# A change to a kernel

A Trainium2 kernel in raw Bass. Each change is traced through the code before it is run; then its result is given, and at the end why.

## The inputs

From the reference program:

~~~python
kernel_name = 'mk_decoder_preln_d2_seqx_r8_45b320'
~~~

The reference program's inputs, by name, type and shape:

~~~text
x: float32 [1, 1024, 128]
ctx_768: float32 [1, 6404, 96]
mask_BxS_bf1: bool [1, 1024]
mask_BxS2_bf1: bool [1, 6404]
L0_attn_norm_w: float32 [128]
L0_attn_in_proj_w: float32 [512, 128]
L0_attn_conv_w: float32 [256, 4]
L0_attn_conv_b: float32 [256]
L0_attn_x_proj_w: float32 [40, 256]
L0_attn_dt_proj_w: float32 [256, 8]
L0_attn_dt_proj_b: float32 [256]
L0_attn_A_log: float32 [256, 16]
L0_attn_D: float32 [256]
L0_attn_out_proj_w: float32 [128, 256]
L0_xattn_Wq: float32 [128, 128]
L0_xattn_bq: float32 [128]
L0_xattn_Wk: float32 [96, 128]
L0_xattn_bk: float32 [128]
L0_xattn_Wv: float32 [96, 128]
L0_xattn_bv: float32 [128]
L0_ffn_gate_w: float32 [128, 8]
L0_ffn_gate_b: float32 [8]
L0_ffn_expert_w: float32 [8, 128, 128]
L0_ffn_expert_b: float32 [8, 128]
L1_attn_WQ: float32 [128, 128]
L1_attn_WK: float32 [128, 128]
L1_attn_WV: float32 [128, 128]
L1_xattn_Wq: float32 [128, 128]
L1_xattn_Wk: float32 [96, 128]
L1_xattn_Wv: float32 [96, 128]
L1_xattn_W_film_in: float32 [128, 256]
L1_xattn_b_film_in: float32 [256]
L1_xattn_W_film_out: float32 [128, 256]
L1_xattn_b_film_out: float32 [256]
L1_xattn_g_norm_in: float32 [128]
L1_xattn_b_norm_in: float32 [128]
L1_xattn_g_norm_out: float32 [128]
L1_xattn_b_norm_out: float32 [128]
L1_xattn_g_ffn: float32 [128]
L1_xattn_b_ffn: float32 [128]
L1_xattn_W1: float32 [128, 512]
L1_xattn_b1: float32 [512]
L1_xattn_W2: float32 [512, 128]
L1_xattn_b2: float32 [128]
L1_xattn_log_dt: float32 [128]
L1_xattn_A_re: float32 [128, 64]
L1_xattn_A_im: float32 [128, 64]
L1_xattn_C_re: float32 [128, 64]
L1_xattn_C_im: float32 [128, 64]
L1_xattn_D_skip: float32 [128]
L1_xattn_mod_gate: float32 []
L1_ffn_ln1_w: float32 [128]
L1_ffn_ln2_w: float32 [128]
L1_ffn_Wq: float32 [128, 128]
L1_ffn_bq: float32 [128]
L1_ffn_Wk: float32 [128, 32]
L1_ffn_bk: float32 [32]
L1_ffn_Wv: float32 [128, 32]
L1_ffn_bv: float32 [32]
L1_ffn_qn_w: float32 [8]
L1_ffn_kn_w: float32 [8]
L1_ffn_Wg: float32 [8, 8]
L1_ffn_bg: float32 [8]
L1_ffn_Wo: float32 [128, 128]
L1_ffn_bo: float32 [128]
L1_ffn_Wr: float32 [128, 8]
L1_ffn_br: float32 [8]
L1_ffn_W1: float32 [8, 128, 512]
L1_ffn_b1: float32 [8, 512]
L1_ffn_W2: float32 [8, 256, 128]
L1_ffn_b2: float32 [8, 128]
~~~

## The kernel

This version passes the check below. Parts that the changes do not touch are left out, as marked.

~~~python
import itertools
from contextlib import ExitStack
import numpy as np
import concourse.bass as bass
from concourse import mybir
ALU = mybir.AluOpType
ACT = mybir.ActivationFunctionType
# ... lines 8 to 13 stand in the diff
D = 128
NT = S // P
S2 = 6404
DC = 96
HALF = 512
LN_EPS = 1e-5
# ... lines 20 to 24 left out
class Memory:
# ... lines 26 to 28 left out
    def sb(self, name, shape, dt=F32):
        return self.ctx.enter_context(self.nc.sbuf_tensor(f"{self.name}_{name}", shape, dt))
    def sem(self, name):
        handle = self.nc.alloc_semaphore(f"{self.name}_{name}")
        self.used.append(handle)
        return handle
def chained(eng, sem):
    count = [0]
    def link(ins):
        count[0] += 1
        ins.then_inc(sem, 1)
        eng.wait_ge(sem, count[0])
# ... lines 41 to 44 left out
def normalise(dve, link, x, stats, mv, rstd, var_ready, root_ready, xn, ready, second_eps=None,
              second=None):
# ... lines 47 to 75 left out
def mamba(nc, g, t, m):
    DI, NS, DR = 2 * D, 16, D // 16
    NC = DI // P
    TAPS = 4
    ps = g["psum"]
# ... lines 81 to 101 left out
    hT = m.sb("hT", [P, S + TAPS - 1])
# ... lines 103 to 111 left out
    rest = m.sb("rest", [BC3, S])
    hi = m.sb("hi", [BC3, S], BF16)
# ... lines 114 to 124 left out
    h_ready, xn_ready, hT_psum, hT_ready, raw_done, tap_done, z_done, xi_copied, z_ready, conv_done, xi_ready = (
        m.sem(n) for n in ("h_ready", "xn_ready", "hT_psum", "hT_ready", "raw_done", "tap_done", "z_done",
                           "xi_copied", "z_ready", "conv_done", "xi_ready"))
    taps_ready, bc_done, dt_copied, bc_read, split_ready, dt_done, abs_ready, relu_ready = (
        m.sem(n) for n in ("taps_ready", "bc_done", "dt_copied", "bc_read", "split_ready", "dt_done", "abs_ready",
                           "relu_ready"))
    soft_ready, delta_ready, du_ready, x_added = (
        m.sem(n) for n in ("soft_ready", "delta_ready", "du_ready", "x_added"))
    b_bcast, c_bcast, b_copied, decay_ready, drive_ready, scanned, read_ready, summed = (
        m.sem(n) for n in ("b_bcast", "c_bcast", "b_copied", "decay_ready", "drive_ready",
                           "scanned", "read_ready", "summed"))
# ... lines 136 to 285 left out
            transpose_tiles(pe, h, g["ident"][:], ps, h_ready, hT_psum)
# ... lines 287 to 436 left out
    k["rows"] = m.sb("s4d_rows", [P, HALF])
    k["ident"] = g["ident"]
    k["sem"] = {n: m.sem(f"s4d_{n}") for n in (
        "loaded", "dt_ready", "parts_ready", "small_ready", "small_done", "j_ready", "j_done",
        "left_ready", "i_ready", "sin_done", "grown", "decayed", "powers", "zeroed", "k_rows", "rows_copied",
        "k_psum", "k_ready")}
# ... lines 443 to 445 left out
    loaded = k["sem"]["loaded"]
# ... lines 447 to 453 left out
    sem = k["sem"]
# ... lines 455 to 471 left out
    link(dve.scalar_tensor_tensor(out=k["grow"][:], in0=k["tanh"][:], scalar=2.0, in1=k["tmp"][:],
                                  op0=ALU.mult, op1=ALU.mult))
    cos_b, sin_b, sin_half = k["angle"][:, 0, :], k["angle"][:, 1, :], k["angle"][:, 2, :]
    tt(k["er"][:], k["grow"][:], cos_b, ALU.mult)
    link(dve.scalar_tensor_tensor(out=k["tmp"][:], in0=sin_half, scalar=-2.0, in1=sin_half,
                                  op0=ALU.mult, op1=ALU.mult))
    tt(k["er"][:], k["er"][:], k["tmp"][:], ALU.add)
    link(dve.scalar_tensor_tensor(out=k["ei"][:], in0=k["grow"][:], scalar=1.0, in1=sin_b,
                                  op0=ALU.add, op1=ALU.mult))
# ... lines 481 to 544 left out
    sem = k["sem"]
# ... lines 546 to 555 left out
    sem = k["sem"]
# ... lines 557 to 579 left out
    sem = k["sem"]
# ... lines 581 to 583 left out
    act.activation(k["rows"][:], bank, ACT.Copy).then_inc(sem["rows_copied"], 1)
def s4d_copy_kernel(act, k, bank, r):
    sem = k["sem"]
# ... lines 587 to 590 left out
    sem = k["sem"]
# ... lines 592 to 600 left out
        last = pe.matmul(bank[32 * (c % 4):32 * (c % 4) + NT, slot * P:(slot + 1) * P], k["left"][:, d, :],
                         k["i_angle"][:, q % RING_Q, c, :], start=True, stop=True,
                         tile_position=(0, 32 * (c % 4)))
    last.then_inc(sem["k_rows"], 1)
def s4d_turn(pe, k, bank, r):
    sem = k["sem"]
# ... lines 607 to 610 left out
        last = pe.transpose(bank[:, slot * P:(slot + 1) * P], k["rows"][:, slot * P:(slot + 1) * P],
                            k["ident"][:])
    last.then_inc(sem["k_psum"], 1)
KT = -(-S2 // P)
K_LAST = S2 - (KT - 1) * P
# ... lines 616 to 628 left out
            "rest": m.sb("film_rest", [P, KEY_RESTS, CHUNK]),
            "hi": m.sb("film_hi", [P, KEY_PARTS, CHUNK], BF16),
            "mid": m.sb("film_mid", [P, KEY_PARTS, CHUNK], BF16),
            "low": m.sb("film_low", [P, KEY_PARTS, CHUNK], BF16),
            "stored": [m.sem(f"film_stored_{r}") for r in range(KEY_PARTS)],
            "sem": {n: m.sem(f"film_{n}") for n in sems}}
# ... lines 635 to 637 left out
                 ).then_inc(f["sem"]["mask_loaded"], 16)
def film_key_store(sp, g, f):
    sem = f["sem"]
# ... lines 641 to 655 left out
    sem = f["sem"]
# ... lines 657 to 660 left out
        pe.wait_ge(sem["rest_ready"], u)
    for b in range(0, w, HALF):
        cols = min(HALF, w - b)
        last = pe.matmul(banks[:, b // HALF, 0:cols], f["w"][:], ctx_T[0:DC, c + b:c + b + cols],
                         start=True, stop=True)
    last.then_inc(sem["psum"], 1)
def film_key_scalar(act, f, wide):
    sem = f["sem"]
    def middle(u):
        w = UNITS[u][1]
        act.wait_ge(sem["rest_ready"], u + 1)
# ... lines 672 to 675 left out
        act.wait_ge(sem["psum"], u + 1)
        film_key_slot(act, f, u)
        act.activation(f["hi"][:, u % KEY_PARTS, 0:w], wide[:, 0:w], ACT.Copy).then_inc(sem["hi_ready"], 1)
        middle(u)
def film_key_vector(dve, f, wide, u):
    sem = f["sem"]
# ... lines 682 to 685 left out
    dve.tensor_tensor(f["rest"][:, u % KEY_RESTS, 0:w], wide[:, 0:w], f["hi"][:, u % KEY_PARTS, 0:w],
                      ALU.subtract).then_inc(sem["rest_ready"], 1)
def film_key_pool(pool, f):
    sem = f["sem"]
# ... lines 690 to 711 left out
NH, DH = 4, 32
def cross_attention(nc, g, t, m):
    CA = DC + 1
    ps = g["psum"]
# ... lines 716 to 735 left out
    chain_dve, chain_pool = m.sem("chain_dve"), m.sem("chain_pool")
    var_ready, root_ready, xn_ready, xT_psum, xT_ready = (
        m.sem(n) for n in ("var_ready", "root_ready", "xn_ready", "xT_psum", "xT_ready"))
    q_done, q_ready, qc_done, qc_ready, score_done, max_read, top_ready = (
        m.sem(n) for n in ("q_done", "q_ready", "qc_done", "qc_ready", "score_done", "max_read",
                           "top_ready"))
    shift_done, shift_ready, prob_psum, prob_ready, pv_done, sum_ready, out_done = (
        m.sem(n) for n in ("shift_done", "shift_ready", "prob_psum", "prob_ready", "pv_done",
                           "sum_ready", "out_done"))
# ... lines 745 to 755 left out
    def pair(n):
        return ps[:, n:n + 2, :].rearrange("p b n -> p (b n)")
# ... lines 758 to 807 left out
            transpose_tiles(pe, xn, g["ident"][:], ps, xn_ready, xT_psum)
# ... lines 809 to 906 left out
def threshold_experts(nc, g, t, m):
    NE = 8
    THRESHOLD = 0.1
    ps = g["psum"]
# ... lines 911 to 914 left out
    logits = m.sb("logits", [P, NT, NE])
# ... lines 916 to 921 left out
    kept = m.sb("kept", [P, NT, NE])
    best = m.sb("best", [P, NT])
# ... lines 924 to 929 left out
    kept_ready, kT_psum, kT_ready, bias_done = (
        m.sem(n) for n in ("kept_ready", "kT_psum", "kT_ready", "bias_done"))
    loaded, chain_dve = m.sem("loaded"), m.sem("chain_dve")
    var_ready, root_ready, xn_ready, xT_psum, xT_ready = (
        m.sem(n) for n in ("var_ready", "root_ready", "xn_ready", "xT_psum", "xT_ready"))
    gate_done, shifted, exp_ready, expert_done, scaled_ready = (
        m.sem(n) for n in ("gate_done", "shifted", "exp_ready", "expert_done", "scaled_ready"))
    first_added, mixed_ready, mixed_added, chain_pool = (
        m.sem(n) for n in ("first_added", "mixed_ready", "mixed_added", "chain_pool"))
    N_LOADS = 4
    def spread(v):
        return v.unsqueeze(2).to_broadcast([P, NT, NE])
# ... lines 942 to 996 left out
            transpose_tiles(pe, xn, g["ident"][:], ps, xn_ready, xT_psum)
# ... lines 998 to 1056 left out
def causal_attention(nc, g, t, m):
    SCALE = float(D) ** -0.5
    ps = g["psum"]
# ... lines 1060 to 1074 left out
    chain_dve = m.sem("chain_dve")
    var_ready, root_ready, xn_ready, xT_psum, xT_ready = (
        m.sem(n) for n in ("var_ready", "root_ready", "xn_ready", "xT_psum", "xT_ready"))
    q_done, k_done, v_done, q_ready, k_ready, v_ready = (
        m.sem(n) for n in ("q_done", "k_done", "v_done", "q_ready", "k_ready", "v_ready"))
    score_done, low_ready, exp_ready, pT_psum, pT_ready, out_done, added = (
        m.sem(n) for n in ("score_done", "low_ready", "exp_ready",
                           "pT_psum", "pT_ready", "out_done", "added"))
# ... lines 1083 to 1097 left out
            def finish(j):
                i = TILES[j]
                dve.wait_ge(exp_ready, j + 1)
                link(dve.reciprocal(share[:, i:i + 1], total[:, i:i + 1]))
                dve.wait_ge(out_done, j + 1)
                dve.scalar_tensor_tensor(out=g["x"][:, i, :], in0=ps[:, 6 + j % 2, 0:D],
                                         scalar=share[:, i:i + 1], in1=g["x"][:, i, :],
                                         op0=ALU.mult, op1=ALU.add).then_inc(added, 1)
# ... lines 1106 to 1122 left out
            transpose_tiles(pe, xn, g["ident"][:], ps, xn_ready, xT_psum)
# ... lines 1124 to 1148 left out
            def turn(j):
                n = TILES[j] + 1
                pe.wait_ge(exp_ready, j + 1)
                if j >= 1:
                    pe.wait_ge(pT_ready, j)
                for k in range(n):
                    last = pe.transpose(ps[:, 4 + k // 4, (k % 4) * P:(k % 4 + 1) * P],
                                        score[:, j % 2, k * P:(k + 1) * P], g["ident"][:])
                last.then_inc(pT_psum, 1)
# ... lines 1158 to 1210 left out
TOP = 32
# ... lines 1212 to 1219 left out
def film_context(nc, g, t, m):
    a = {"qa": m.sb("qa", [P, NH, S], BF16), "qb": m.sb("qb", [P, NH, S], BF16),
# ... lines 1222 to 1227 left out
         "q_rows": nc.dram_tensor("q_rows", (3, P, S), BF16).ap(), "other_tiles": m.sem("other_tiles"),
         "ffn_loaded": m.sem("ffn_loaded"),
         "w_vf_store": nc.dram_tensor("film_w_vf", (DC, 4 * D), F32).ap(),
         "kf_store": nc.dram_tensor("film_kf", (P, N_SLOT * 2 * D), F32).ap(),
         "u_store": nc.dram_tensor("film_u", (P, NT * D), F32).ap()}
# ... lines 1233 to 1592 left out
        def turn(n, part):
            if part == 0:
                pe.wait_ge(mean_ready, n + 1)
                if n >= 1:
                    pe.wait_ge(mT_ready, n)
            for b, r in tiles(PIECES[n % NCH][1])[2 * part:2 * part + 2]:
                last = pe.transpose(ps[0:r, 6, b:b + P], mean[:, n % MEANS, b:b + r], g["ident"][:])
            i, u = divmod(n, NCH)
            if part == 1 and u == NCH - 1 and i >= 1:
                last = pe.transpose(ps[0:DC, 6, 3 * P:4 * P], c_tok[:], g["ident"][:])
            if part == 1:
                last.then_inc(mT_psum, 1)
# ... lines 1605 to 1742 left out
NF = 2 * S
# ... lines 1744 to 1746 left out
N_SLOT, N_EVEN = len(SLOTS), 5
# ... lines 1748 to 2158 left out
def film_out_ffn(nc, g, t, m, a):
    HID = 4 * D
    NH_ = HID // P
    ps = g["psum"]
    w1, b1, w2, b2, g_ffn, b_ffn, gain, shift = (
        a["ffn"][n] for n in ("w1", "b1", "w2", "b2", "g_ffn", "b_ffn", "gain", "shift"))
    warm = m.sb("warm", [P, 1])
    xt = m.sb("xt", [P, NT, D])
    h = m.sb("h", [P, NT, D])
    hT = m.sb("hT", [P, S])
    act_T = m.sb("act_T", [P, NH_, S])
# ... lines 2170 to 2173 left out
    chain_dve, h_ready, hT_psum, hT_ready, u_done, act_ready, out_done, normed = (
# ... lines 2175 to 2179 left out
    def tiles(v):
        return v.unsqueeze(1).to_broadcast([P, NT, D])
    with nc.Block() as block:
        @block.vector
        def _(dve):
# ... lines 2185 to 2191 left out
            for n in range(2):
                rows = slice(4 * n, 4 * n + 4)
# ... lines 2194 to 2202 left out
        def _(act):
            root(act, norm[0]["rstd"], 1, var_ready[0], root_ready[0])
            act.activation(warm[:], b_ffn, ACT.Gelu)
            for n in range(2):
                act.wait_ge(hT_psum, 4 * (n + 1))
                act.activation(hT[:, n * HALF:(n + 1) * HALF], ps[:, n, :], ACT.Identity,
                               scale=g_ffn[:, 0:1], bias=b_ffn[:, 0:1]).then_inc(hT_ready, 1)
            for unit in range(2 * NH_):
                n, q = divmod(unit, NH_)
                act.wait_ge(u_done, unit + 1)
                act.activation(act_T[:, q, n * HALF:(n + 1) * HALF], u_bank(unit), ACT.Gelu,
                               bias=b1[:, q:q + 1]).then_inc(act_ready, 1)
            root(act, norm[1]["rstd"], 1, var_ready[1], root_ready[1])
        @block.tensor
        def _(pe):
            transpose_tiles(pe, h, g["ident"][:], ps, h_ready, hT_psum)
            for unit in range(2 * NH_):
                n, q = divmod(unit, NH_)
                if q == 0:
                    pe.wait_ge(hT_ready, n + 1)
                if unit >= U_BANKS:
                    pe.wait_ge(act_ready, unit - U_BANKS + 1)
                pe.matmul(u_bank(unit), w1[:, q * P:(q + 1) * P], hT[:, n * HALF:(n + 1) * HALF], start=True,
                          stop=True).then_inc(u_done, 1)
            for n in range(2):
                pe.wait_ge(act_ready, NH_ * (n + 1))
                for i in range(4 * n, 4 * n + 4):
                    for q in range(NH_):
                        last = pe.matmul(ps[:, 6 + n, (i % 4) * D:(i % 4 + 1) * D], act_T[:, q, i * P:(i + 1) * P],
                                         w2[:, q, :], start=q == 0, stop=q == NH_ - 1)
                last.then_inc(out_done, 1)
HQ, HKV, HD = 16, 4, 8
HQK = HQ + HKV
PARTS9 = 9 * HD
# ... lines 2237 to 2249 stand in the diff
        a["split"] = mm.sb("split", [P, NT, HQK, SPLIT], BF16)
        a["v"] = mm.sb("v", [P, NT, HKV, OUT])
        for name in ("ident", "above", "below"):
            a[name] = mm.sb(name, [P, P], BF16)
        with ExitStack() as inner:
            gqa_project(nc, g, t, Memory(nc, inner, "gqa_project"), a)
# ... lines 2256 to 2262 left out
def gqa_project(nc, g, t, m, a):
    ps = g["psum"]
    WQKV = (HQ + 2 * HKV) * HD
    w, bias = m.sb("w", [P, WQKV]), m.sb("bias", [P, WQKV])
    ln_w = m.sb("ln_w", [P, 1])
    cos, sin = m.sb("cos", [P, NT, HD // 2]), m.sb("sin", [P, NT, HD // 2])
    qn_w, kn_w = m.sb("qn_w", [P, HD]), m.sb("kn_w", [P, HD])
    stats, mv, rstd = m.sb("stats", [P, NT, 6]), m.sb("mv", [P, NT, 2]), m.sb("rstd", [P, NT, 2])
    h, hT = m.sb("h", [P, NT, D]), m.sb("hT", [P, S])
    qkv = m.sb("qkv", [P, NT, HQ + 2 * HKV, HD])
    turned = m.sb("turned", [P, NT, HQK, HD])
    half = m.sb("half", [P, 2, NT, HQK, HD // 2])
    square = m.sb("square", [P, NT * HQK, HD])
    scale = m.sb("scale", [P, NT * HQK])
    eps = m.sb("eps", [P, 1])
    part = m.sb("part", [P, 3, NT, HQK, HD], BF16)
    rest = m.sb("rest", [P, NT, HQK, HD])
    loaded, chain_dve, var_ready, root_ready, h_ready, hT_psum, hT_ready = (
        m.sem(n) for n in ("loaded", "chain_dve", "var_ready", "root_ready", "h_ready", "hT_psum", "hT_ready"))
    qkv_done, qkv_ready, turned_ready, square_ready, scale_ready, weighted, part_ready = (
        m.sem(n) for n in ("qkv_done", "qkv_ready", "turned_ready", "square_ready", "scale_ready", "weighted",
# ... lines 2284 to 2288 left out
    with nc.Block() as block:
        @block.sync
        def _(sp):
            for dst, src in ((w[:], t["L1_Wqkv"]), (bias[:], t["L1_bqkv"].to_broadcast([P, WQKV])),
                             (ln_w[:], t["L1_ffn_ln1_w"].unsqueeze(1)),
                             (cos[:], t["rope_cos"].rearrange("(i p) c -> p i c", p=P)),
                             (sin[:], t["rope_sin"].rearrange("(i p) c -> p i c", p=P)),
                             (qn_w[:], t["L1_ffn_qn_w"].unsqueeze(0).to_broadcast([P, HD])),
# ... lines 2297 to 2314 stand in the diff
                             t["L1_ffn_Wg"]).then_inc(a["prefetched"], 16)
        @block.vector
        def _(dve):
            link = chained(dve, chain_dve)
            link(dve.memset(eps[:], 1e-6))
            normalise(dve, link, g["x"], stats, mv, rstd, var_ready, root_ready, a["xn"], h_ready,
                      1e-6, h)
            HH = HD // 2
            dve.wait_ge(loaded, 16 * N_LOADS)
            for n in range(2):
                half_rows = slice(4 * n, 4 * n + 4)
                for b in range(2 * n, 2 * n + 2):
                    dve.wait_ge(qkv_done, 2 * (b + 1))
                    dve.tensor_tensor(qkv[:, 2 * b:2 * b + 2].rearrange("p i h c -> p i (h c)"),
                                      ps[:, 4 + b, 0:2 * WQKV].rearrange("p (i n) -> p i n", i=2),
                                      bias[:].unsqueeze(1).to_broadcast([P, 2, WQKV]), ALU.add).then_inc(qkv_ready, 1)
                dve.wait_ge(qkv_ready, 2 * (n + 1))
                x1 = qkv[:, half_rows, 0:HQK, 0:HH]
# ... lines 2333 to 2341 left out
                rows = turned[:, half_rows]
# ... lines 2343 to 2345 left out
            dve.reduce_sum(scale[:], square[:], AX).then_inc(square_ready, 1)
            dve.wait_ge(scale_ready, 1)
# ... lines 2348 to 2350 left out
            dve.tensor_copy(part[:, 0], turned[:]).then_inc(part_ready, 1)
            dve.wait_ge(part_ready, 1)
            link(dve.tensor_tensor(rest[:], turned[:], part[:, 0], ALU.subtract))
            dve.tensor_copy(part[:, 1], rest[:]).then_inc(part_ready, 1)
            dve.wait_ge(part_ready, 2)
            dve.tensor_tensor(part[:, 2], rest[:], part[:, 1], ALU.subtract).then_inc(part_ready, 1)
# ... lines 2357 to 2389 left out
        def _(act):
            root(act, rstd, 2, var_ready, root_ready)
            act.wait_ge(loaded, 16 * N_LOADS)
            for n in range(2):
                act.wait_ge(hT_psum, 4 * (n + 1))
                act.activation(hT[:, n * HALF:(n + 1) * HALF], ps[:, n, :], ACT.Copy,
                               scale=ln_w[:, 0:1]).then_inc(hT_ready, 1)
# ... lines 2397 to 2411 left out
def gqa_attend(nc, g, t, m, a):
    SCALE = float(HD) ** -0.5
    ps = g["psum"]
    split = a["split"]
    ident, above, below = a["ident"], a["above"], a["below"]
# ... lines 2417 to 2420 left out
    rest = m.sb("rest", [P, 2, NT])
    prob = m.sb("prob", [P, 2, NT, S])
    chain_dve = m.sem("chain_dve")
# ... lines 2424 to 2428 left out
    def pair(n, cols):
        return ps[:, n:n + 2, :].rearrange("p b n -> p (b n)")[:, 0:cols]
# ... lines 2431 to 2433 left out
    def pieces(h, k):
        def count(k):
            return -(-(S - k * P) // HALF)
        first = h * sum(map(count, range(NT))) + sum(map(count, range(k)))
# ... lines 2438 to 2445 left out
    with nc.Block() as block:
        @block.tensor
        def _(pe):
            def turn(head, rows, done, bank=turned_bank):
                for i in range(NT):
                    last = pe.transpose(bank[0:rows, i * P:(i + 1) * P], split[:, i, head, 0:rows],
                                        ident[:])
                last.then_inc(done, 1)
# ... lines 2454 to 2523 left out
        def _(dve):
# ... lines 2525 to 2527 left out
            for step in range(STEPS + 1):
                h, k = divmod(step - OUT_LAG - NT, NT)
                if k == 0 and 0 <= h < HQ:
                    dve.wait_ge(pv_done, h + 1)
                    rows = a["stack"][64 * (h % 2):64 * (h % 2) + 64, h // 2, :]
# ... lines 2533 to 2549 left out
        def _(act):
# ... lines 2551 to 2557 left out
            for step in range(STEPS):
# ... lines 2559 to 2566 left out
                if 0 <= h < HQ:
                    if h >= 2 and k == 0:
                        act.wait_ge(pv_done, h - 1)
                    for n, q, w in pieces(h, k):
                        act.wait_ge(prob_psum, n + 1)
                        act.activation(prob[:, h % 2, k, q:q + w], ps[:, 4 + n % 2, 0:w], ACT.Exp,
                                       scale=SCALE).then_inc(prob_ready, 1)
def gqa_output(nc, g, t, m, a):
# ... lines 2575 to 2577 left out
    chain_dve, oT_psum, oT_ready, gate_done, gate_ready, gT_ready, out_done = (
# ... lines 2579 to 2582 left out
    turned, o_ready = m.sem("turned"), m.sem("o_ready")
    with nc.Block() as block:
        @block.tensor
        def _(pe):
# ... lines 2587 to 2591 left out
            pe.wait_ge(o_ready, HQ)
            for i in range(NT):
                pe.transpose(ps[:, i // 4, (i % 4) * P:(i % 4 + 1) * P], o[:, i, :],
                             g["ident"][:]).then_inc(oT_psum, 1)
            pe.wait_ge(a["prefetched"], 16 * N_PREFETCH)
            for n in range(2):
                pe.wait_ge(oT_ready, n + 1)
                pe.matmul(ps[:, 2 + n, :], w_g[:], oT[:, n * HALF:(n + 1) * HALF], start=True,
                          stop=True).then_inc(gate_done, 1)
# ... lines 2601 to 2605 left out
        def _(act):
            for n in range(2):
                act.wait_ge(oT_psum, 4 * (n + 1))
                act.activation(oT[:, n * HALF:(n + 1) * HALF], ps[:, n, :], ACT.Copy).then_inc(oT_ready, 1)
            for n in range(2):
                act.wait_ge(gate_done, n + 1)
                act.activation(gate_T[:, n * HALF:(n + 1) * HALF], ps[:, 2 + n, :], ACT.Sigmoid,
                               bias=b_g[:, 0:1]).then_inc(gate_ready, 1)
        @block.vector
        def _(dve):
            link = chained(dve, chain_dve)
            for k in range(HQ // 2):
                dve.wait_ge(turned, k + 1)
# ... lines 2619 to 2627 left out
            dve.wait_ge(o_ready, HQ)
            dve.wait_ge(a["prefetched"], 16 * N_PREFETCH)
            link(dve.tensor_tensor(a["xn"][:], a["xn"][:], b_o[:].unsqueeze(1).to_broadcast([P, NT, D]), ALU.add))
            for n in range(2):
                cols = slice(n * HALF, (n + 1) * HALF)
                dve.wait_ge(oT_ready, n + 1)
                dve.wait_ge(gate_ready, n + 1)
                dve.tensor_tensor(gT[:, cols], oT[:, cols], gate_T[:, cols], ALU.mult).then_inc(gT_ready, 1)
            for n in range(2):
                rows = slice(4 * n, 4 * n + 4)
                dve.wait_ge(out_done, 4 * (n + 1))
                dve.tensor_tensor(a["xn"][:, rows, :], a["xn"][:, rows, :],
                                  ps[:, 6 + n, :].rearrange("p (i d) -> p i d", d=D), ALU.add)
# ... lines 2641 to 2669 stand in the diff
            link = chained(dve, chain_dve)
            for i in range(NT):
                last = dve.bn_stats(stats[:, i, :], x1[:, i, :])
            link(last)
            for i in range(NT):
                last = dve.bn_aggr(mv[:, i, :], stats[:, i, :])
            link(last)
            link(dve.tensor_tensor(scale[:], mv[:, :, 0], mv[:, :, 0], ALU.mult))
            dve.scalar_tensor_tensor(out=scale[:], in0=scale[:], scalar=1e-6, in1=mv[:, :, 1],
                                     op0=ALU.add, op1=ALU.add).then_inc(scale_sq, 1)
            dve.wait_ge(scale_ready, 1)
            link(dve.reciprocal(scale[:], scale[:]))
# ... lines 2682 to 2749 stand in the diff
            act.activation(scale[:], scale[:], ACT.Sqrt).then_inc(scale_ready, 1)
            for n in range(2):
# ... lines 2752 to 2822 stand in the diff
    k = np.array(SLOTS)[None, :, None] + NR * np.arange(P)[None, None, :]
    turns = 2.0 * np.pi * (np.arange(P)[:, None, None] * k % NF) / NF
    ahead = np.stack([np.cos(turns), np.sin(turns), -np.sin(turns)], 2).astype(np.float32)
# ... lines 2826 to 2832 stand in the diff
            "above_diagonal": above, "ident": np.eye(P, dtype=np.float32), "onehot3": onehot3}
def laid_out(a):
    w = {k: v for k, v in a.items() if k.startswith("L")}
    w["x"] = a["x"].reshape(S, D)
    w["ctx"] = a["ctx_768"].reshape(S2, DC)
# ... lines 2838 to 2852 left out
    w["text_mask"] = a["mask_BxS_bf1"].reshape(S).view(np.uint8)
    for n in ("A_re", "A_im", "C_re", "C_im"):
        w[f"s4d_{n.lower()}"] = np.tile(a[f"L1_xattn_{n}"].T, (2, 1))
    w["mod_gate"] = a["L1_xattn_mod_gate"].reshape(1, 1)
    w["L1_b1_T"] = a["L1_xattn_b1"].reshape(4, P).T
# ... lines 2858 to 2864 stand in the diff
def decoder(nc, t):
    g = {}
    with ExitStack() as whole:
        g["psum"] = whole.enter_context(nc.psum_tensor("psum", [P, 8, HALF], F32))
        g["x"] = whole.enter_context(nc.sbuf_tensor("residual", [P, NT, D], F32))
        g["ident"] = whole.enter_context(nc.sbuf_tensor("ident", [P, P], F32))
        g["ones"] = whole.enter_context(nc.sbuf_tensor("ones", [1, HALF], F32))
# ... lines 2872 to 2877 stand in the diff
        g["ctx_T"] = first.enter_context(nc.sbuf_tensor("ctx_T", [DC + 1, S2], F32))
        Memory.used.clear()
        for part in PARTS:
            with ExitStack() as ctx:
                part(nc, g, t, Memory(nc, ctx, part.__name__))
# ... lines 2883 to 2916 left out
~~~

## The check

Each version is built for the chip and then run in the instruction-level simulator with its race detector on. The run must end, and the outputs must be finite and agree with the reference within bounds. A version can fail by a data race, a semaphore race, a deadlock, NaN or inf, wrong values, a read of memory that it has not written, or a refusal by the build. The simulator fills memory that was never written with NaN and refuses most reads of bytes that still belong to an earlier tile.

## Change 1, to the kernel above

~~~diff
--- before.py
+++ after.py
@@ -8,6 +8,8 @@
 F32 = mybir.dt.float32
 BF16 = mybir.dt.bfloat16
 U8 = mybir.dt.uint8
+I32 = mybir.dt.int32
+U32 = mybir.dt.uint32
 AX = mybir.AxisListType.X
 P = 128
 S = 1024
@@ -2237,13 +2239,21 @@
 SPLIT = PARTS9 + 3
 OUT = HD + 1
 NE, EH = 8, 256
-N_PREFETCH = 11 + HQ
+N_PREFETCH = 10 + HQ
+NTE = NT + NE - 1
+ROW = 2 * D + 4
+W1_AT, W2_AT, B1_AT, B2_AT, EW = 0, 2 * EH, 2 * EH + 2 * D, 2 * EH + 2 * D + 4, 2 * EH + 3 * D + 4
+PLAN = {"before": (0, P), "steps": (P, P + NT), "upto": (P + NT, P + NT + NE * NE),
+        "slots": (P + NT + NE * NE, P + NT + NE * NE + NTE)}
 def gqa_experts(nc, g, t, m):
     a = {"xn": m.sb("xn", [P, NT, D]), "stack": m.sb("stack", [P, HQ // 2, HALF])}
     a["weights"] = {n: m.sb(n, s) for n, s in (
         ("w_g", [P, D]), ("b_g", [P, 1]), ("w_o", [P, D]), ("b_o", [P, D]),
-        ("ln_w", [P, 1]), ("w_r", [P, NE]), ("b_r", [P, NE]), ("order", [P, NE]),
-        ("w1", [P, NE, 2 * EH]), ("b1", [P, NE, 4]), ("w2", [P, NE, 2, D]), ("b2", [NE, D]))}
+        ("ln_w", [P, 1]), ("w_r", [P, NE]), ("b_r", [P, NE]), ("order", [P, NE]))}
+    a["plan"] = m.sb("plan", [P, PLAN["slots"][1]])
+    a["ids"] = m.sb("ids", [P, NT], I32)
+    a["blank"] = m.sb("blank", [P, ROW])
+    a["blank_loaded"] = m.sem("blank_loaded")
     a["zeroed"], a["prefetched"] = m.sem("zeroed"), m.sem("prefetched")
     with ExitStack() as ctx:
         mm = Memory(nc, ctx, "gqa")
@@ -2297,18 +2307,18 @@
                              (kn_w[:], t["L1_ffn_kn_w"].unsqueeze(0).to_broadcast([P, HD])),
                              (masks_f[:, 0, :], t["above_diagonal"]), (masks_f[:, 1, :], t["below_diagonal"])):
                 sp.dma_start(dst, src).then_inc(loaded, 16)
+            sp.dma_start(a["blank"][:], t["blank_rows"]).then_inc(a["blank_loaded"], 16)
             wt = a["weights"]
             for dst, src in ((wt["b_g"][:], t["L1_bg_rep"].rearrange("o d -> d o")), (wt["w_o"][:], t["L1_ffn_Wo"]),
                              (wt["b_o"][:], broadcast_row("L1_ffn_bo", t)),
                              (wt["ln_w"][:], t["L1_ffn_ln2_w"].unsqueeze(1)),
                              (wt["w_r"][:], t["L1_ffn_Wr"]), (wt["b_r"][:], t["L1_ffn_br"].unsqueeze(0).to_broadcast([P, NE])),
                              (wt["order"][:], t["order"]),
-                             (wt["w1"][:], t["L1_ffn_W1"].rearrange("e p n -> p e n")),
-                             (wt["w2"][:], t["L1_ffn_W2"].rearrange("e (q p) d -> p e q d", p=P)),
-                             (wt["b2"][:], t["L1_ffn_b2"])):
+                             (a["plan"][:], t["dispatch_plan"]), (a["ids"][:], t["token_ids"])):
                 sp.dma_start(dst, src).then_inc(a["prefetched"], 16)
-            sp.dma_start(wt["b1"][:], t["L1_eb1_T"].rearrange("(e q p) -> p e q", e=NE, p=P),
-                         allow_slow_non_contiguous=True).then_inc(a["prefetched"], 16)
+            sp.wait_ge(a["blank_loaded"], 16)
+            sp.dma_start(g["slots"].rearrange("(k p) c -> p k c", p=P),
+                         a["blank"][:].unsqueeze(1).to_broadcast([P, NTE, ROW])).then_inc(a["prefetched"], 16)
             sp.wait_ge(a["zeroed"], 1)
             for h in range(HQ):
                 sp.dma_start(wt["w_g"][h * HD:(h + 1) * HD, h * HD:(h + 1) * HD],
@@ -2641,29 +2651,45 @@
 def top_expert(nc, g, t, m, a):
     ps = g["psum"]
     x1 = a["xn"]
-    ln_w, w_r, b_r, w1, b1, w2, b2, order = (
-        a["weights"][n] for n in ("ln_w", "w_r", "b_r", "w1", "b1", "w2", "b2", "order"))
+    ln_w, w_r, b_r, order = (a["weights"][n] for n in ("ln_w", "w_r", "b_r", "order"))
+    plan = {n: a["plan"][:, lo:hi] for n, (lo, hi) in PLAN.items()}
+    upto = plan["upto"].rearrange("p (e n) -> p e n", n=NE)
+    weights = m.sb("weights", [P, NTE, EW])
     stats, mv = m.sb("stats", [P, NT, 6]), m.sb("mv", [P, NT, 2])
     scale = m.sb("scale", [P, NT])
-    h, hT = m.sb("h", [P, NT, D]), m.sb("hT", [P, S])
+    rows, slot_rows = m.sb("rows", [P, NT, ROW]), m.sb("slot_rows", [P, NTE, ROW])
+    h, rest = rows[:, :, 0:D], rows[:, :, D:2 * D]
+    hT = m.sb("hT", [P, S])
+    ones = m.sb("ones", [P, P])
     best = m.sb("best", [P, NT])
-    rank = m.sb("rank", [P, NT, NE])
-    own = m.sb("own", [P, NT, NE])
-    logits = m.sb("logits", [P, NT, NE])
-    sig = m.sb("sig", [P, 2, S])
-    act_T = m.sb("act_T", [P, 2, 2, S])
-    kept = m.sb("kept", [P, 2, NT, D])
-    own_T = m.sb("own_T", [NE, S])
-    oT_psum, oT_ready, bias_done, bias_read, result, stored = (
-        m.sem(n) for n in ("oT_psum", "oT_ready", "bias_done", "bias_read", "result", "stored"))
-    CHOOSE_AT, BIAS_AT = 0, 2
-    chain_dve, scale_sq, scale_ready, h_ready, hT_psum, hT_ready, logit_done = (
-        m.sem(n) for n in ("chain_dve", "scale_sq", "scale_ready", "h_ready",
-                           "hT_psum", "hT_ready", "logit_done"))
-    u_done, sig_ready, act_ready, y_done, y_read, added, sum_ready = (
-        m.sem(n) for n in ("u_done", "sig_ready", "act_ready", "y_done", "y_read", "added", "sum_ready"))
-    def pair(n):
-        return ps[:, 2 * n:2 * n + 2, :].rearrange("p b n -> p (b n)")
+    rank, logits = m.sb("rank", [P, NT, NE]), m.sb("logits", [P, NT, NE])
+    own = m.sb("own", [P, NT + 1, NE])
+    more, upto_tiles = m.sb("more", [P, NE, NT]), m.sb("upto_tiles", [P, NE, NE])
+    tiles, ends, starts = m.sb("tiles", [P, NE]), m.sb("ends", [P, NE]), m.sb("starts", [P, NE])
+    place, place_f, place_u = m.sb("place", [P, NT, NE]), m.sb("place_f", [P, NT]), m.sb("place_u", [P, NT], U32)
+    past, owner_f = m.sb("past", [P, NTE, NE - 1]), m.sb("owner_f", [P, NTE])
+    owner = m.sb("owner", [P, NTE], I32)
+    warm = m.sb("warm", [P, 1])
+    slot_T, sig, act_T = m.sb("slot_T", [P, NTE, P]), m.sb("sig", [P, NTE, 2, P]), m.sb("act_T", [P, NTE, 2, P])
+    result = m.sb("result", [P, NTE, D])
+    chain_dve, scale_sq, scale_ready, h_ready, hT_psum, hT_ready, logit_done, consts_set, rest_ready, ids_set = (
+        m.sem(n) for n in ("chain_dve", "scale_sq", "scale_ready", "h_ready", "hT_psum", "hT_ready", "logit_done",
+                           "consts_set", "rest_ready", "ids_set"))
+    own_ready, counted, place_ready, owner_ready, scattered = (
+        m.sem(n) for n in ("own_ready", "counted", "place_ready", "owner_ready", "scattered"))
+    turn_done, turned, gate_done, value_done, sig_ready, act_ready, y_done, result_ready, stored = (
+        m.sem(n) for n in ("turn_done", "turned", "gate_done", "value_done", "sig_ready", "act_ready", "y_done",
+                           "result_ready", "stored"))
+    GROUPS = ((0, 2), (2, 6), (6, NTE))
+    weights_read = [m.sem(f"weights_read{k}") for k in range(NTE)]
+    group_read = [m.sem(f"group_read{n}") for n in range(len(GROUPS))]
+    COUNT_BANK, TURN_BANK, GATE_BANK, VALUE_BANK, SECOND_BANK = 7, 0, 2, 4, 6
+    def gate_out(k, q):
+        return ps[:, GATE_BANK + k % 2, q * P:(q + 1) * P]
+    def value_out(k, q):
+        return ps[:, VALUE_BANK + k % 2, q * P:(q + 1) * P]
+    def second_out(k):
+        return ps[:, SECOND_BANK + k % 2, 0:D]
     with nc.Block() as block:
         @block.vector
         def _(dve):
@@ -2682,68 +2708,77 @@
             for i in range(NT):
                 dve.tensor_scalar(h[:, i, :], x1[:, i, :], scale[:, i:i + 1], None,
                                   ALU.mult).then_inc(h_ready, 1)
-            link(dve.tensor_tensor(g["x"][:], g["x"][:], x1[:], ALU.add))
             def spread(v):
                 return v.unsqueeze(2).to_broadcast([P, NT, NE])
-            def choose():
-                dve.wait_ge(logit_done, 1)
-                link(dve.tensor_tensor(logits[:], ps[:, 6, 0:NT * NE].rearrange("p (i e) -> p i e", e=NE),
-                                       b_r[:].unsqueeze(1).to_broadcast([P, NT, NE]), ALU.add))
-                link(dve.reduce_max(best[:], logits[:], AX))
-                link(dve.tensor_tensor(rank[:], logits[:], spread(best[:]), ALU.is_equal))
-                link(dve.tensor_tensor(rank[:], rank[:], order[:].unsqueeze(1).to_broadcast([P, NT, NE]), ALU.mult))
-                link(dve.reduce_max(best[:], rank[:], AX))
-                dve.tensor_tensor(own[:], rank[:], spread(best[:]), ALU.is_equal).then_inc(sum_ready, 1)
-                dve.wait_ge(sum_ready, 1)
-            def add_bias():
-                dve.wait_ge(bias_done, 1)
-                dve.tensor_tensor(g["x"][:], g["x"][:], pair(3).rearrange("p (i d) -> p i d", d=D),
-                                  ALU.add).then_inc(bias_read, 1)
-            def keep(e):
-                dve.wait_ge(y_done, e + 1)
-                if e >= 2:
-                    dve.wait_ge(added, e - 1)
-                dve.tensor_tensor(kept[:, e % 2], pair(3).rearrange("p (i d) -> p i d", d=D),
-                                  own[:, :, e:e + 1].to_broadcast([P, NT, D]), ALU.mult).then_inc(y_read, 1)
-            for e in range(NE):
+            dve.wait_ge(logit_done, 1)
+            link(dve.tensor_tensor(logits[:], ps[:, 6, 0:NT * NE].rearrange("p (i e) -> p i e", e=NE),
+                                   b_r[:].unsqueeze(1).to_broadcast([P, NT, NE]), ALU.add))
+            link(dve.reduce_max(best[:], logits[:], AX))
+            link(dve.tensor_tensor(rank[:], logits[:], spread(best[:]), ALU.is_equal))
+            link(dve.tensor_tensor(rank[:], rank[:], order[:].unsqueeze(1).to_broadcast([P, NT, NE]), ALU.mult))
+            link(dve.reduce_max(best[:], rank[:], AX))
+            dve.wait_ge(consts_set, 2)
+            dve.tensor_tensor(own[:, 0:NT], rank[:], spread(best[:]), ALU.is_equal).then_inc(own_ready, 1)
+            dve.wait_ge(counted, 1)
+            before = ps[:, COUNT_BANK, 0:NT * NE].rearrange("p (i e) -> p i e", e=NE)
+            number = ps[:, COUNT_BANK, NT * NE:(NT + 1) * NE]
+            link(dve.tensor_tensor(more[:], number.unsqueeze(2).to_broadcast([P, NE, NT]),
+                                   plan["steps"].unsqueeze(1).to_broadcast([P, NE, NT]), ALU.is_gt))
+            link(dve.reduce_sum(tiles[:], more[:], AX))
+            link(dve.tensor_tensor(upto_tiles[:], tiles[:].unsqueeze(1).to_broadcast([P, NE, NE]), upto, ALU.mult))
+            link(dve.reduce_sum(ends[:], upto_tiles[:], AX))
+            link(dve.tensor_tensor(starts[:], ends[:], tiles[:], ALU.subtract))
+            link(dve.scalar_tensor_tensor(out=place[:], in0=starts[:].unsqueeze(1).to_broadcast([P, NT, NE]),
+                                          scalar=float(P), in1=before, op0=ALU.mult, op1=ALU.add))
+            dve.wait_ge(own_ready, 1)
+            link(dve.tensor_tensor(place[:], place[:], own[:, 0:NT], ALU.mult))
+            link(dve.reduce_sum(place_f[:], place[:], AX))
+            dve.tensor_copy(place_u[:], place_f[:]).then_inc(place_ready, 1)
+            link(dve.tensor_tensor(past[:], plan["slots"].unsqueeze(2).to_broadcast([P, NTE, NE - 1]),
+                                   ends[:, 0:NE - 1].unsqueeze(1).to_broadcast([P, NTE, NE - 1]), ALU.is_ge))
+            link(dve.reduce_sum(owner_f[:], past[:], AX))
+            dve.tensor_copy(owner[:], owner_f[:]).then_inc(owner_ready, 1)
+            def finish(k):
+                dve.wait_ge(y_done, k + 1)
+                dve.tensor_tensor(result[:, k, :], second_out(k), slot_rows[:, k, D:2 * D],
+                                  ALU.add).then_inc(result_ready, 1)
+            for k in range(NTE):
                 for q in range(2):
-                    n = 2 * e + q
-                    dve.wait_ge(u_done, 2 * n + 2)
-                    dve.wait_ge(sig_ready, n + 1)
-                    if e >= 2:
-                        dve.wait_ge(y_done, e - 1)
-                    dve.scalar_tensor_tensor(out=act_T[:, e % 2, q, :], in0=pair((2 * n + 1) % 3),
-                                             scalar=b1[:, e, q:q + 1], in1=sig[:, q, :],
-                                             op0=ALU.add, op1=ALU.mult).then_inc(act_ready, 1)
-                    if n == CHOOSE_AT:
-                        choose()
-                    if n == BIAS_AT:
-                        add_bias()
-                if e >= 1:
-                    keep(e - 1)
-            e = NE - 1
-            dve.wait_ge(y_done, e + 1)
-            dve.wait_ge(added, e)
-            for n in range(2):
-                rows = slice(4 * n, 4 * n + 4)
-                link(dve.tensor_tensor(kept[:, e % 2, rows], ps[:, 6 + n, :].rearrange("p (i d) -> p i d", d=D),
-                                       own[:, rows, e:e + 1].to_broadcast([P, 4, D]), ALU.mult))
-                dve.tensor_tensor(g["x"][:, rows], g["x"][:, rows], kept[:, e % 2, rows],
-                                  ALU.add).then_inc(result, 1)
+                    dve.wait_ge(value_done, k + 1)
+                    dve.wait_ge(sig_ready, 2 * k + q + 1)
+                    dve.scalar_tensor_tensor(out=act_T[:, k, q, :], in0=value_out(k, q), scalar=weights[:, k, B1_AT + q:B1_AT + q + 1],
+                                             in1=sig[:, k, q, :], op0=ALU.add, op1=ALU.mult).then_inc(act_ready, 1)
+                if k >= 1:
+                    finish(k - 1)
+            finish(NTE - 1)
         @block.sync
         def _(sp):
-            out = t["out"].rearrange("(i p) d -> p i d", p=P)
-            for n in range(2):
-                sp.wait_ge(result, n + 1)
-                sp.dma_start(out[:, 4 * n:4 * n + 4], g["x"][:, 4 * n:4 * n + 4]).then_inc(stored, 16)
-            sp.wait_ge(stored, 32)
+            sp.wait_ge(owner_ready, 1)
+            for k in range(NTE):
+                expert = sp.value_load(owner[0:1, k:k + 1], min_val=0, max_val=NE - 1)
+                sp.dma_start(weights[:, k, :], t["L1_expert_w"][bass.ds(expert, 1)].rearrange("o p n -> p (o n)")
+                             ).then_inc(weights_read[k], 16)
+            sp.wait_ge(stored, 16 * NTE)
         @block.gpsimd
         def _(pool):
-            pool.wait_ge(bias_read, 1)
-            for e in range(NE - 1):
-                pool.wait_ge(y_read, e + 1)
-                pool.tensor_tensor(g["x"][:], g["x"][:], kept[:, e % 2], ALU.add).then_inc(added, 1)
-                pool.wait_ge(added, e + 1)
+            pool.memset(ones[:], 1.0).then_inc(consts_set, 1)
+            pool.memset(own[:, NT, :], 0.0).then_inc(consts_set, 1)
+            pool.memset(rows[:, :, 2 * D:ROW], 0.0).then_inc(consts_set, 1)
+            pool.wait_ge(consts_set, 3)
+            pool.tensor_copy(rows[:, :, 2 * D:2 * D + 1].bitcast(I32), a["ids"][:].unsqueeze(2)).then_inc(ids_set, 1)
+            pool.tensor_tensor(rest, g["x"][:], x1[:], ALU.add).then_inc(rest_ready, 1)
+            pool.wait_ge(ids_set, 1)
+            pool.wait_ge(rest_ready, 1)
+            pool.wait_ge(h_ready, NT)
+            pool.wait_ge(place_ready, 1)
+            for i in range(NT):
+                pool.indirect_dma_start(g["slots"], bass.IndirectOffsetOnAxis(ap=place_u[:, i:i + 1], axis=0),
+                                        rows[:, i, :], None).then_inc(scattered, 16)
+            for k in range(NTE):
+                pool.wait_ge(result_ready, k + 1)
+                pool.indirect_dma_start(
+                    t["out"], bass.IndirectOffsetOnAxis(ap=slot_rows[:, k, 2 * D:2 * D + 1].bitcast(U32), axis=0),
+                    result[:, k, :], None, bounds_check=S - 1, oob_is_err=False).then_inc(stored, 16)
         @block.scalar
         def _(act):
             act.wait_ge(scale_sq, 1)
@@ -2752,71 +2787,79 @@
                 act.wait_ge(hT_psum, 4 * (n + 1))
                 act.activation(hT[:, n * HALF:(n + 1) * HALF], ps[:, n, :], ACT.Copy,
                                scale=ln_w[:, 0:1]).then_inc(hT_ready, 1)
-            for e in range(NE):
+            act.activation(warm[:], ln_w[:], ACT.Sigmoid)
+            act.wait_ge(scattered, 16 * NT)
+            for n, (lo, hi) in enumerate(GROUPS):
+                act.dma_start(slot_rows[:, lo:hi, :],
+                              g["slots"][lo * P:hi * P, :].rearrange("(k p) c -> p k c", p=P)
+                              ).then_inc(group_read[n], 16)
+            def copy_turned(k):
+                act.wait_ge(turn_done, k + 1)
+                act.activation(slot_T[:, k, :], ps[:, TURN_BANK + k % 2, 0:P], ACT.Copy,
+                               scale=ln_w[:, 0:1]).then_inc(turned, 1)
+            copy_turned(0)
+            for k in range(NTE):
+                if k + 1 < NTE:
+                    copy_turned(k + 1)
                 for q in range(2):
-                    n = 2 * e + q
-                    act.wait_ge(u_done, 2 * n + 1)
-                    if n >= 2:
-                        act.wait_ge(act_ready, n - 1)
-                    act.activation(sig[:, q, :], pair((2 * n) % 3), ACT.Sigmoid,
-                                   bias=b1[:, e, 2 + q:3 + q]).then_inc(sig_ready, 1)
-                    if n == CHOOSE_AT + 1:
-                        act.wait_ge(oT_psum, 1)
-                        act.activation(own_T[:], pair(3)[0:NE, :], ACT.Copy).then_inc(oT_ready, 1)
+                    act.wait_ge(gate_done, k + 1)
+                    act.activation(sig[:, k, q, :], gate_out(k, q), ACT.Sigmoid,
+                                   bias=weights[:, k, B1_AT + 2 + q:B1_AT + 3 + q]).then_inc(sig_ready, 1)
         @block.tensor
         def _(pe):
             transpose_tiles(pe, h, g["ident"][:], ps, h_ready, hT_psum)
-            def route():
-                for i in range(NT):
-                    last = pe.matmul(ps[:, 6, i * NE:(i + 1) * NE], hT[:, i * P:(i + 1) * P], w_r[:], start=True,
-                                     stop=True)
-                last.then_inc(logit_done, 1)
-            def turn_own():
-                pe.wait_ge(sum_ready, 1)
-                for i in range(NT):
-                    last = pe.transpose(ps[0:NE, 6 + i // 4, (i % 4) * P:(i % 4 + 1) * P], own[:, i, :],
-                                        g["ident"][:])
-                last.then_inc(oT_psum, 1)
-            def own_bias():
-                pe.wait_ge(oT_ready, 1)
-                for i in range(NT):
-                    last = pe.matmul(ps[:, 6 + i // 4, (i % 4) * D:(i % 4 + 1) * D],
-                                     own_T[:, i * P:(i + 1) * P], b2[:], start=True, stop=True)
-                last.then_inc(bias_done, 1)
             pe.wait_ge(hT_ready, 2)
-            def expert_out(e):
-                pe.wait_ge(act_ready, 2 * (e + 1))
-                if e >= 1:
-                    pe.wait_ge(y_read, e)
-                else:
-                    pe.wait_ge(bias_read, 1)
-                for i in range(NT):
-                    out = ps[:, 6 + i // 4, (i % 4) * D:(i % 4 + 1) * D]
+            for i in range(NT):
+                last = pe.matmul(ps[:, 6, i * NE:(i + 1) * NE], hT[:, i * P:(i + 1) * P], w_r[:], start=True,
+                                 stop=True)
+            last.then_inc(logit_done, 1)
+            pe.wait_ge(consts_set, 2)
+            pe.wait_ge(own_ready, 1)
+            pe.matmul(ps[:, COUNT_BANK, 0:(NT + 1) * NE], plan["before"], own[:].rearrange("p i e -> p (i e)"),
+                      start=True, stop=False)
+            for i in range(NT):
+                last = pe.matmul(ps[:, COUNT_BANK, (i + 1) * NE:(NT + 1) * NE], ones[:],
+                                 own[:, i:i + 1, :].to_broadcast([P, NT - i, NE]), start=False, stop=i == NT - 1)
+            last.then_inc(counted, 1)
+            def turn(k):
+                for n, (lo, _) in enumerate(GROUPS):
+                    if k == lo:
+                        pe.wait_ge(group_read[n], 16)
+                if k >= 2:
+                    pe.wait_ge(turned, k - 1)
+                pe.transpose(ps[:, TURN_BANK + k % 2, 0:P], slot_rows[:, k, 0:D],
+                             g["ident"][:]).then_inc(turn_done, 1)
+            def first_layer(k):
+                pe.wait_ge(turned, k + 1)
+                pe.wait_ge(weights_read[k], 16)
+                if k >= 2:
+                    pe.wait_ge(sig_ready, 2 * (k - 1))
+                    pe.wait_ge(act_ready, 2 * (k - 1))
+                for out, first, done in ((gate_out, 2, gate_done), (value_out, 0, value_done)):
                     for q in range(2):
-                        last = pe.matmul(out, act_T[:, e % 2, q, i * P:(i + 1) * P], w2[:, e, q, :],
-                                         start=q == 0, stop=q == 1)
+                        unit = first + q
+                        last = pe.matmul(out(k, q), weights[:, k, W1_AT + unit * P:W1_AT + (unit + 1) * P], slot_T[:, k, :],
+                                         start=True, stop=True)
+                    last.then_inc(done, 1)
+            def second_layer(k):
+                if k >= 2:
+                    pe.wait_ge(result_ready, k - 1)
+                pe.matmul(second_out(k), g["ones"][0:1, 0:P], weights[0:1, k, B2_AT:B2_AT + D],
+                          start=True, stop=False)
+                for q in range(2):
+                    pe.wait_ge(act_ready, 2 * k + q + 1)
+                    last = pe.matmul(second_out(k), act_T[:, k, q, :],
+                                     weights[:, k, W2_AT + q * D:W2_AT + (q + 1) * D], start=False, stop=q == 1)
                 last.then_inc(y_done, 1)
-            for e in range(NE):
-                for q in range(2):
-                    for k in (2 + q, q):
-                        n = 2 * (2 * e + q) + (k < 2)
-                        if n >= 3:
-                            pe.wait_ge(sig_ready, (n - 3) // 2 + 1)
-                            if (n - 3) % 2:
-                                pe.wait_ge(act_ready, (n - 3) // 2 + 1)
-                        for c in range(2):
-                            last = pe.matmul(ps[:, 2 * (n % 3) + c, :], w1[:, e, k * P:(k + 1) * P],
-                                             hT[:, c * HALF:(c + 1) * HALF], start=True, stop=True)
-                        last.then_inc(u_done, 1)
-                    if 2 * e + q == CHOOSE_AT:
-                        route()
-                    if 2 * e + q == CHOOSE_AT + 1:
-                        turn_own()
-                    if 2 * e + q == BIAS_AT:
-                        own_bias()
-                if e >= 1:
-                    expert_out(e - 1)
-            expert_out(NE - 1)
+            turn(0)
+            turn(1)
+            for k in range(NTE):
+                first_layer(k)
+                if k + 2 < NTE:
+                    turn(k + 2)
+                if k >= 1:
+                    second_layer(k - 1)
+            second_layer(NTE - 1)
 def shape_constants():
     onehot3 = np.tile(np.eye(32, dtype=np.float32), (3, 1))
     above = np.triu(np.full((P, P), NEG, np.float32), 1)
@@ -2826,7 +2869,14 @@
     index = np.concatenate([np.arange(P), P * np.arange(NT)]).astype(np.float32)
     quarter = np.where(np.arange(P) < P // 2, 0.25, 0.0).astype(np.float32).reshape(P, 1)
     freqs = np.outer(np.arange(S), 1.0 / 10000.0 ** (np.arange(0, HD, 2) / HD)).astype(np.float32)
-    return {"rope_cos": np.cos(freqs), "rope_sin": np.sin(freqs), "below_diagonal": above.T,
+    upto = np.tril(np.ones((8, 8))).reshape(-1)
+    plan = np.concatenate([np.triu(np.ones((P, P)), 1),
+                           np.tile(np.concatenate([P * np.arange(NT), upto, np.arange(NTE)]), (P, 1))], 1)
+    blank = np.zeros((P, ROW), np.int32)
+    blank[:, 2 * D] = 2 * S - 1
+    return {"dispatch_plan": plan.astype(np.float32), "blank_rows": blank.view(np.float32),
+            "token_ids": np.arange(S, dtype=np.int32).reshape(NT, P).T,
+            "rope_cos": np.cos(freqs), "rope_sin": np.sin(freqs), "below_diagonal": above.T,
             "order": np.tile(np.arange(8, 0, -1, dtype=np.float32), (P, 1)),
             "dft_ahead": ahead, "dft_back": ahead.transpose(3, 1, 2, 0),
             "s4d_index": np.tile(index, (P, 1)), "s4d_quarter": quarter,
@@ -2858,7 +2908,9 @@
     w["L1_Wqkv"] = np.concatenate([a[f"L1_ffn_W{k}"] for k in "qkv"], 1)
     w["L1_bqkv"] = np.concatenate([a[f"L1_ffn_b{k}"] for k in "qkv"]).reshape(1, -1)
     w["L1_bg_rep"] = np.tile(a["L1_ffn_bg"], HQ).reshape(1, -1)
-    w["L1_eb1_T"] = a["L1_ffn_b1"].reshape(-1)
+    w["L1_expert_w"] = np.concatenate([
+        a["L1_ffn_W1"], a["L1_ffn_W2"].reshape(NE, 2, P, D).transpose(0, 2, 1, 3).reshape(NE, P, 2 * D),
+        a["L1_ffn_b1"].reshape(NE, 4, P).transpose(0, 2, 1), np.repeat(a["L1_ffn_b2"][:, None, :], P, 1)], 2)
     w.update(shape_constants())
     return w
 PARTS = [mamba, cross_attention, threshold_experts, causal_attention, film_context, gqa_experts]
@@ -2872,6 +2924,7 @@
         g["ctx_rows"] = whole.enter_context(nc.sbuf_tensor("ctx_rows", [P, KT, DC + 1], F32))
         g["k_tok"] = whole.enter_context(nc.sbuf_tensor("s4d_k_tok", [P, NT, D], F32))
         g["k_rows"] = nc.dram_tensor("film_k_rows", (3, P, S2), BF16).ap()
+        g["slots"] = nc.dram_tensor("expert_slots", (NTE * P, ROW), F32).ap()
         g["mask_row"] = nc.dram_tensor("film_mask_row", (1, S2), BF16).ap()
         first = whole.enter_context(ExitStack())
         film = whole.enter_context(ExitStack())
~~~

### Trace

1. Hunks, in order.
 - dtypes: I32 and U32 added.
 - constants: N_PREFETCH becomes 10 + HQ, NTE = 15, ROW = 260, EW = 900. Expert weights leave `a["weights"]`; `plan`, `ids`, `blank` and `blank_loaded` are added.
 - gqa_project sync: loads of blank, plan and ids, and a broadcast store into `g["slots"]`.
 - top_expert declarations: SBUF buffers, semaphores, banks 0-7 reassigned.
 - vector, sync, pool: routing by counts, 15 weight loads by register, 8 scatters to slots, 15 scatters to `out`.
 - scalar, tensor: three slot loads; one 128-token tile per slot through both layers.
 - host: `dispatch_plan`, `blank_rows`, `token_ids`, `L1_expert_w`; DRAM `expert_slots`.

2. Does the prefetch count agree? The loop has b_g, w_o, b_o, ln_w, w_r, b_r, order, plan, ids: 9. The slots store makes 10, then HQ loads of w_g. The total equals N_PREFETCH. `sp.wait_ge(a["blank_loaded"], 16)` orders the store's source. gqa_output waits for the full `prefetched` in an earlier Block, so blanks, plan and ids have landed before top_expert.

3. Layout sums. Plan: 128 + 8 + 64 + 15 = 215 host columns, the same as `PLAN["slots"][1]`. Expert row: 512 + 256 + 4 + 128 = 900; W2_AT 512, B1_AT 768, B2_AT 772, end 900. W2's transpose gives (p, q, d), which matches `W2_AT + q * D`. b1 transposes to [P,4], with value bias q and gate bias 2 + q, as in the removed code.

4. Space. top_expert in bytes: weights 54000, rows 8320, slot_rows 15600, hT 4096, ones 512, slot_T 7680, sig 15360, act_T 15360, result 7680, and about 2600 of small tiles: about 131200. The gqa level holds xn 4096, stack 16384, w_g, w_o and b_o 1536, plan 860, blank 1040, ids and small ones about 140: about 24050. The printed `whole` tensors: 4096 + 512 + 2048 + 51·97·4 = 19788 + 4096 = 30540. The sum is about 185800. If ctx_T (6404·4 = 25616) were still live, about 211400, against about 208 KiB usable by the Trainium skill's SBUF page. Counting only the printed tensors, even that fits, by about 1.4 KB. Where `first` closes, and what `film` holds, is left out; no overflow is shown.

5. Counting matmul. `plan["before"]` is triu with offset 1, so out[p] counts own rows p' < p. The first matmul writes bank 7, columns 0:72, start=True. Trip i = 0 adds tile 0's totals to columns 8:72; i = 4 to 40:72; i = 7 to 64:72. Columns 64:72 end as the expert totals, since own[:, 8] is zero. Does the missing stop on columns 0:64 matter? For the sums it does not: the Trainium skill's PSUM page says `last_mm` behaves as 0, and the first matmul set the bits of all 72 columns, so the later ones add. Who writes ones and own[:, 8]? Pool, with consts_set 1 and 2; PE waits for 2. Could the third memset meet that wait? Each Q7 core works in order and an instruction completes only when all cores finish, so the third increment cannot precede the second.

6. Routing arithmetic. `number > 128·j` summed over j is ceil(number/128). ends is the inclusive sum, starts = ends − tiles. place = 128·starts + before, masked by own. Example, counts 130 and 894: tiles 2 and 7, starts 0 and 2; expert 1's first token goes to 256. Worst total for 1024 tokens and 8 experts is 15 = NTE. Owner counts ends ≤ k over seven experts, so it lies in 0..7, inside max_val. Unused slots take some valid expert and blank rows. Each vector instruction has at most one PSUM input, and the steps are chained by `link`; own is awaited through own_ready.

7. Row assembly. Pool zeroes columns 256:260, then `pool.wait_ge(consts_set, 3)` before the id copy, so column 256 is ordered. `rest` reads g["x"] and x1, neither written in this Block. Pool then waits for ids_set, rest_ready, h_ready 8 and place_ready before the scatters, so all 260 columns are written. place_u is U32 from exact integers below 2^24. No Pool operand is in PSUM.

8. Do the scatters collide? Places are unique, so the eight unordered DMAs touch different rows of slots; the blanks landed earlier. `act.wait_ge(scattered, 16 * NT)` waits for all 128, so sharing one semaphore is safe. The slot loads each have their own `group_read`; groups (0,2), (2,6), (6,15) cover every slot. `turn` waits at k = 0, 2 and 6.

9. Output scatter. A filled row carries its token id, a blank one 2047 > 1023, dropped by `bounds_check=S - 1, oob_is_err=False`. Every token occupies one slot, so every out row is written once and the 15 DMAs are disjoint. Is slot_rows landed for Pool? result_ready follows y_done, PE's turn and group_read. SP's `stored` wait is the full 240. A detector that treated every indirect target as the whole tensor would object; nothing printed shows that.

10. Weights. SP waits owner_ready, loads a register per k and uses it on the leading axis of `L1_expert_w`; the destination is [P,900]. PE waits `weights_read[k]`; scalar and vector get their bias columns behind gate_done and value_done. Whether 15 loaded values fit the engine's registers is not printed.

11. Banks. transpose_tiles uses 0 and 1; turn(0) comes after hT_ready 2. turn(k) for k = 2 waits turned 1, for k = 14 turned 13: the previous use of that bank is read. Gate banks 2/3 wait sig_ready 2(k−1), value banks 4/5 act_ready 2(k−1); each bank has a single reading engine, and its done fires after both q. Bank 6 held logits, read before own_ready. Does second_out(1) overwrite bank 7 while counts are read? Its ones matmul precedes that slot's act_ready wait, but PE has passed group_read, behind scattered and place_ready, and place_ready comes after the linked read of `before`. From k = 2 result_ready k−1 guards reuse. The bias matmul starts the group, and the two W2 matmuls accumulate on the same columns.

12. Deadlock. PE turn(0), turn(1); scalar copies 0 and then 1 before gate 0. first_layer(0) needs turned 1; first_layer(1) needs turned 2, given before scalar waits gate_done. second_layer(0) needs act_ready 2. Vector does slot 1's acts and then finish(0). Middle: at k = 7 first_layer needs turned 8 and sig_ready/act_ready 12, from slot 5; second_layer(6) needs result_ready 5, which vector gives after slot 5's acts. At k = 14 no further turn; second_layer(14) needs result_ready 13, from finish(12) after slot 13's acts. No cycle. Scalar's scattered wait follows its hT work, which PE needed.

13. Uninitialised reads. Slots are blanked fully, weights tiles are written whole, and ids as float bits are tiny finite values moved by DMA only. `g["ones"]` sits in `whole`; its fill is left out. The matmul with a three-dimensional broadcast moving operand has the right count, 8·(8−i).

14. Weighing. No printed line fails. The riskiest new access is the indirect scatter to slots followed by the reload on another queue, closed by `act.wait_ge(scattered, 16 * NT)`. Residual risk lies in unprinted space, registers and the handling of dynamic targets. The forecast is a pass.

Verdict before the run: it passes the check (chance of passing: 77 in 100).

### Result

The version passed the check. It also gave the right result on a Trainium2 chip.

## Why change 1 passed

A near version failed with a data race:

~~~text
PsumBankConflict: PSUM bank conflict (core 0): Activation READ(psum) and the earlier PE WRITE(psum) both use PSUM bank 0, partitions 0-31, and nothing orders them: the earlier instruction is PE instruction #4910 and engine Activation is only synchronized with PE instructions through #4909.
Prior Instruction I-23871 :  PE Matmult out=[dt.float32@psum_set+128:[[4096, 128], [1, 128]]] in=[dt.float32@ident_set:[[128, 128], [1, 128]], dt.float32@top_expert_slot_rows_set+260:[[3900, 128], [1, 128]]] start_tensor_calc=True stop_tensor_calc=True is_transpose=True tile_size=(128, 128) tile_position=(0, 0)  update:S[top_expert_turn_done]++1
[cut]
~~~

From that version to this one (the hunks that bear on the fault; 2 others are left out):

~~~diff
--- before.py
+++ after.py
@@ -2684,9 +2684,9 @@
     weights_read = [m.sem(f"weights_read{k}") for k in range(NTE)]
     group_read = [m.sem(f"group_read{n}") for n in range(len(GROUPS))]
-    COUNT_BANK, TURN_BANK, FIRST_BANK, SECOND_BANK = 7, 0, 1, 4
+    COUNT_BANK, TURN_BANK, GATE_BANK, VALUE_BANK, SECOND_BANK = 7, 0, 2, 4, 6
     def gate_out(k, q):
-        return ps[:, FIRST_BANK + k % 3, 2 * q * P:(2 * q + 1) * P]
+        return ps[:, GATE_BANK + k % 2, q * P:(q + 1) * P]
     def value_out(k, q):
-        return ps[:, FIRST_BANK + k % 3, (2 * q + 1) * P:(2 * q + 2) * P]
+        return ps[:, VALUE_BANK + k % 2, q * P:(q + 1) * P]
     def second_out(k):
         return ps[:, SECOND_BANK + k % 2, 0:D]
@@ -2796,5 +2796,5 @@
             def copy_turned(k):
                 act.wait_ge(turn_done, k + 1)
-                act.activation(slot_T[:, k, :], ps[:, TURN_BANK, k % 4 * P:(k % 4 + 1) * P], ACT.Copy,
+                act.activation(slot_T[:, k, :], ps[:, TURN_BANK + k % 2, 0:P], ACT.Copy,
                                scale=ln_w[:, 0:1]).then_inc(turned, 1)
             copy_turned(0)
@@ -2826,17 +2826,20 @@
                     if k == lo:
                         pe.wait_ge(group_read[n], 16)
-                if k >= 4:
-                    pe.wait_ge(turned, k - 3)
-                pe.transpose(ps[:, TURN_BANK, k % 4 * P:(k % 4 + 1) * P], slot_rows[:, k, 0:D],
+                if k >= 2:
+                    pe.wait_ge(turned, k - 1)
+                pe.transpose(ps[:, TURN_BANK + k % 2, 0:P], slot_rows[:, k, 0:D],
                              g["ident"][:]).then_inc(turn_done, 1)
             def first_layer(k):
                 pe.wait_ge(turned, k + 1)
                 pe.wait_ge(weights_read[k], 16)
-                if k >= 3:
-                    pe.wait_ge(act_ready, 2 * (k - 2))
-                for q in range(2):
-                    for out, unit, done in ((gate_out(k, q), 2 + q, gate_done), (value_out(k, q), q, value_done)):
-                        pe.matmul(out, weights[:, k, W1_AT + unit * P:W1_AT + (unit + 1) * P], slot_T[:, k, :],
-                                  start=True, stop=True).then_inc(done, 1)
+                if k >= 2:
+                    pe.wait_ge(sig_ready, 2 * (k - 1))
+                    pe.wait_ge(act_ready, 2 * (k - 1))
+                for out, first, done in ((gate_out, 2, gate_done), (value_out, 0, value_done)):
+                    for q in range(2):
+                        unit = first + q
+                        last = pe.matmul(out(k, q), weights[:, k, W1_AT + unit * P:W1_AT + (unit + 1) * P], slot_T[:, k, :],
+                                         start=True, stop=True)
+                    last.then_inc(done, 1)
             def second_layer(k):
                 if k >= 2:
~~~

The near version broke on a PSUM bank that PE writes while another engine reads a different part of it. The message names bank 0 and PE instruction #4910. Its operands, `psum_set+128` and `top_expert_slot_rows_set+260`, place it in `turn(1)`, columns 128 to 255. The scalar read is then likely `copy_turned(0)`, ordered only through #4909, likely `turn(0)`.

In the near version `TURN_BANK` held four slots side by side, and `turn` waited on `turned` only from k = 4, so `turn(1)` ran free beside that read. Disjoint columns do not help. The deciding rule comes from the message and from the Trainium skill's PSUM page: two engines must be ordered per bank and quadrant, not per address.

Here `ps[:, TURN_BANK + k % 2, 0:P]` puts `turn(1)` in bank 1, and `pe.wait_ge(turned, k - 1)` holds `turn(2)` until the slot 0 copy is done. `GATE_BANK` 2 frees bank 1 for this.

The near version also put gate and value columns in one bank, a likely further conflict, which the printed message does not show. Now each bank pair has one reader, its increment follows both q matmuls, and reuse waits for `sig_ready` and `act_ready` of slot k − 2. The chip run of this version was right; the near version on a chip is not run.

The trace in hindsight. The forecast was right. Step 11 decided it: "the previous use of that bank is read" and one reading engine per gate or value bank are exactly what the near version lacked. Step 13 has "moved by DMA only" for the ids; `pool.tensor_copy` also moves them, in the I32 view, into `rows`. Step 14 ranked the scatter and reload as riskiest, while the near run broke on PSUM. The recount gives 10 + HQ prefetch transfers (one of them the store to `slots`), 215 plan columns, 900 weight columns and, for the printed tensors with ctx_T still live, about 211400 bytes. Step 4 rested on the unprinted closing of `first` and `film` and, without saying so, of the `ctx` stack that holds `split` and `v`, step 10 on register space, step 9 on how indirect targets are tracked, step 13 on the fill of `g["ones"]`. The pass settles these for the build and the simulator.

To carry over. When a per-slot pipeline rotates through PSUM, check for each PE write that every other engine's read of the same bank and quadrant is ordered before or after it, even when the columns are disjoint; rotating by bank with a wait on the slot two back does this here.
